# A change to a kernel

A Trainium2 kernel in raw Bass. Each change is traced through the code before it is run; then its result is given, and at the end why.

## The inputs

From the reference program:

~~~python
kernel_name = 'mk_gnn_resnorm_d2_gnn_r8_43d098'
~~~

The reference program's inputs, by name, type and shape:

~~~text
x: float32 [6250, 128]
src: int32 [100000]
dst: int32 [100000]
edge_attr_64: float32 [100000, 64]
edge_weight: float32 [100000]
L0_gnn_Wm: float32 [257, 128]
L0_gnn_bm: float32 [128]
L0_gnn_W1: float32 [256, 128]
L0_gnn_b1: float32 [128]
L0_gnn_W2: float32 [128, 128]
L0_gnn_b2: float32 [128]
L1_gnn_node_att_W: float32 [3, 128, 128]
L1_gnn_rel_att_W: float32 [3, 128, 128]
L1_gnn_rel_att_W1: float32 [3, 64, 128]
L1_gnn_rel_att_b1: float32 [3, 128]
L1_gnn_rel_att_W2: float32 [3, 128]
L1_gnn_rel_att_b2: float32 [3]
L1_gnn_node_fc_W: float32 [128, 128]
L1_gnn_node_fc_b: float32 [128]
L1_gnn_edge_fc_W: float32 [64, 64]
L1_gnn_edge_fc_b: float32 [64]
L1_gnn_out_fc_W: float32 [256, 128]
L1_gnn_out_fc_b: float32 [128]
L1_gnn_gate_W: float32 [128, 1]
L1_gnn_gate_b: float32 [1]
~~~

## The kernel

This version passes the check below. Parts that the changes do not touch are left out, as marked.

~~~python
from collections import namedtuple
from contextlib import ExitStack
import concourse.bass as bass
from concourse import mybir
F32 = mybir.dt.float32
I32 = mybir.dt.int32
BF16 = mybir.dt.bfloat16
F32R = mybir.dt.float32r
ALU = mybir.AluOpType
ACT = mybir.ActivationFunctionType
X = mybir.AxisListType.X
P = 128
N, E, D, DE, M = 6250, 100000, 128, 64, 3
# ... lines 14 to 17 left out
JP = JC * P
GJ = 4
NG = 8
IJ = GJ * NG
TAIL = 4
NBLK = -(-N // P)
CB = 7
CN = CB * P
NCH = NBLK // CB
NP = NBLK * P
# ... lines 28 to 36 left out
G4 = GJ * P
# ... lines 38 to 40 left out
assert MAXIT * IJ + TAIL * GJ <= JP and NBLK == CB * NCH and NT < PAD_DST
# ... lines 42 to 51 left out
    def link(self, ins):
        self.add(ins)
        self.wait()
# ... lines 55 to 70 left out
def tensors(nc, ctx):
# ... lines 72 to 82 left out
    t["iota_c"] = sb("iota_c", [P, NBLK])
    t["end_idx"] = sb("end_idx", [P, NBLK], I32)
    t["tile_of_job"] = sb("tile_of_job", [P, JC], I32)
    t["hT"] = sb("hT", [P, ACCW])
    t["has_n"] = sb("has_n", [P, NBLK])
    t["gate_n"] = sb("gate_n", [P, NBLK])
    t["acc"] = sb("acc", [P, 5, ACCW])
# ... lines 90 to 106 left out
class RunsInput:
    def __init__(self, nc, ctx, new_sems, t):
# ... lines 109 to 112 left out
        self.ca = ca = region(nc, ctx, "b_region", 8190)
        self.cb = cb = Carve(t["acc"][:, 2:5, :].rearrange("p a b -> p (a b)"))
        self.H = cb(HB * ST16 * P).rearrange("p (k f) -> p k f", f=P)
        self.rows = cb(RG * G4).rearrange("p (s j f) -> p s j f", s=RG, j=GJ)
        self.idx, self.wgt, self.rst = ca(EP, I32), ca(EP), ca(EP)
        self.sideI = ca(4, I32)
        self.weT, self.w1, self.be = ca(2 * DE, parts=DE), ca(M * P, parts=DE), ca(1, parts=DE)
# ... lines 120 to 154 left out
def phase_tables(nc, new_sems, t, i, d, runs, block):
    (ld, ldw, cst, ch, stt, peS, peR, pb, bcp, rt, rtc, rw) = new_sems(
# ... lines 157 to 161 left out
    ca = Carve(t["acc"][:, 0:2, :].rearrange("p a b -> p (a b)"))
    v3 = lambda ap, a: ap.rearrange("p (a b) -> p a b", a=a)
    dI = v3(ca(TC * P, I32), TC)
    prevI = v3(ca(TC * P, I32), TC)
    srcI = v3(ca(TC * P, I32), TC)
    rec = v3(ca(TC * TW), TC)
# ... lines 168 to 176 left out
    turned = [ca(G4) for _ in range(2)]
    bank = t["psum"]
# ... lines 179 to 181 left out
    def _(pool):
# ... lines 183 to 187 left out
        c.add(nc.gpsimd.affine_select(out=ident[:, :], in_=ident[:, :], compare_op=ALU.not_equal, fill=1.0,
                                      base=0, pattern=[[-1, P]], channel_multiplier=1))
        c.add(nc.gpsimd.affine_select(out=upper, in_=ones, compare_op=ALU.is_gt, fill=0.0,
                                      base=0, pattern=[[1, P]], channel_multiplier=-1))
# ... lines 192 to 195 left out
        c.add(nc.gpsimd.iota(t["iota_c"][:, :], [[P, NBLK]], base=0, channel_multiplier=1,
# ... lines 197 to 206 left out
    def _(sp):
        def tiles(ap, off):
            return ap[off:off + TC * P * P].rearrange("(c p e) -> p c e", p=P, e=P)
        def store_product(c):
            sp.wait_ge(bcp, c + 1)
            sp.dma_start(d["B"][c * CN:(c + 1) * CN, :].rearrange("(b p) f -> p b f", p=P),
                         v3(bo[c % BB], CB)).then_inc(bst[c % BB], 16)
# ... lines 214 to 228 left out
        sp.wait_ge(ch, CH_REC)
# ... lines 230 to 232 left out
    def tables_chain(dve, c):
# ... lines 234 to 239 left out
        real = v3(cmp, TC)
        c.link(nc.vector.scalar_tensor_tensor(real, dd, float(PAD_DST), dd, ALU.is_lt, ALU.mult))
# ... lines 242 to 248 left out
        c.add(nc.vector.tensor_tensor_scan(kcum[:, 1:TC], ones[:, 0:TC - 1], km[:, 0:TC - 1], 0.0,
                                           ALU.mult, ALU.add))
# ... lines 251 to 274 left out
    def b_products(pe):
# ... lines 276 to 285 left out
        for c in range(NCH):
            if c == 4:
                pe.wait_ge(ch, CH_KM)
# ... lines 289 to 292 left out
    def start_rows(pe):
        pe.wait_ge(ch, CH_NIT)
        for k in range(TC):
            last = nc.tensor.matmul(bank[2 + k // 4][:, k % 4 * P:k % 4 * P + P],
                                    rec[:, k, START:START + 1].to_broadcast([P, P]), ident[:, :],
# ... lines 298 to 338 left out
    return Tables(ch, stt, cst, tables_chain, tile_starts, tiles_of_jobs, b_products, start_rows, raw_turned, raw_products,
                  raw_copies)
Tables = namedtuple("Tables", "ch stt cst tables_chain tile_starts tiles_of_jobs b_products start_rows raw_turned raw_products raw_copies")
# ... lines 342 to 351 left out
    _, v = nc.values_load_multi_w_load_instructions(
        ring[0:1, at:at + count], engines=[eng_type], min_val=0, max_val=N,
        skip_runtime_bounds_check_because="the table's entries are held to at most N when it is made")
# ... lines 355 to 359 left out
def gather_rows(nc, pool, t, table, idx, rows, idx_ready, rows_used, rows_turned, weights_turned, gathered, after_first,
# ... lines 361 to 376 left out
    rest = iterations_but_one(pool, t)
    with pool.Fori(0, rest) as it:
# ... lines 379 to 385 left out
    for q in range(TAIL):
        pool.wait_ge(idx_ready, rest * NG + (NG + q + 1))
        pool.wait_ge(rows_used, rest * NG + (NG + q + 1))
# ... lines 389 to 408 left out
NC4 = -(-NBLK // 4)
def widths(c):
    z = min(4, NBLK - 4 * c)
    return z, z * P
# ... lines 413 to 416 left out
def jobs_of(t):
    return (t["acc"][:, 2:5, :].rearrange("p a b -> p (a b)")[:, JOB_AT:JOB_AT + JC * TW]
            .rearrange("p (a b) -> p a b", a=JC))
def phase_runs(nc, new_sems, t, i, d, runs, tables, jr, block):
    with ExitStack() as ctx:
        (pre, pre2, ch, ex, flg, hse, tm, ra, dt, gc, ohd, sel, cnt, has, fxi, fxd, enT, enc, enb,
         hr, hrc, gd, h1, h1c, h2, h2d, xbd, owp, owc, ows) = new_sems(*["b_" + n for n in (
                "fold_product", "fold_copied", "chain", "extra_chain", "flag_rows",
                "setup_done", "mlp_product", "relu_done", "dots_done", "gates_copied", "owner_marked",
# ... lines 426 to 435 left out
        ca, cb, rows, H = runs.ca, runs.cb, runs.rows, runs.H
# ... lines 437 to 439 left out
        rt = [[c(2 * G4) for _ in range(M)] for c in (cb, other)]
        wgt, rst, dF = runs.wgt, runs.rst, ca(EP + 1)
        dI = rst.bitcast(I32)
        ea = cb(2 * UC * G4).rearrange("p (s e) -> p s e", s=2 * UC)
        gout = [cb(G4) for _ in range(2)]
        wf, w2m = ca(M * P), ca(M * W)
        weT, w1, be, b1, w2, wwb, sideI = runs.weT, runs.w1, runs.be, runs.b1, runs.w2, runs.wwb, runs.sideI
        bf = ca(M)
        side = ca(4)
        mine = ca(NBLK), ca(NBLK)
# ... lines 450 to 452 left out
        cp = ca(2 * NBLK).rearrange("p (a b) -> p a b", a=2)
# ... lines 454 to 456 left out
        total, prev = ca(NBLK), ca(NBLK)
# ... lines 458 to 460 left out
        hrep, G = cb(G4), cb(G4)
        att, rel, o1, o2, wout = runs.att, runs.rel, runs.o1, runs.o2, runs.wout
        xT = t["hT"]
        negH1 = t["acc"][:, 0, :]
        xb = t["acc"][:, 1, 0:NP].rearrange("p (b f) -> p b f", f=P)
        bank, banks = t["psum"], t["banks"]
# ... lines 467 to 478 left out
        def _(pool):
            for g in range(RAW, PG):
                if g >= RG:
                    pool.wait_ge(ch, s_done(GJ * (g - RG) + GJ - 1))
# ... lines 483 to 493 left out
            pool.wait_ge(tables.ch, CH_TJ)
# ... lines 495 to 512 left out
        def _(sp):
            sp.wait_ge(owc, 1)
            sp.dma_start(d["wout"], wout).then_inc(ows, 16)
            for b in range(EP // ST16):
                s = b % HB
                steps = ST16 if b < EP // ST16 - 1 else ST16 // LASTST
                for a in range(0, ST16, steps):
                    sp.wait_ge(ch, r_done(ST16 * b + a + steps - 1))
# ... lines 521 to 523 left out
                if b == X_AT:
                    sp.wait_ge(runs.tables_stored, 2 * 16)
                    sp.wait_ge(tables.stt, 16)
                    sp.wait_ge(tables.ch, CH_TJ)
# ... lines 528 to 532 left out
        def _(pe):
# ... lines 534 to 540 left out
            nc.tensor.matmul(bank[2][:, 0:P], cross.to_broadcast([P, P]), ident[:, :], start=True, stop=True)
            nc.tensor.matmul(bank[2][:, P:2 * P], pen.to_broadcast([P, P]), ident[:, :], start=True, stop=True
# ... lines 543 to 552 left out
            pe.wait_ge(tables.ch, CH_ROWS)
# ... lines 554 to 572 left out
            def dots(u):
# ... lines 574 to 576 left out
                for m in range(M):
                    for h in range(2):
                        last = nc.tensor.matmul(bank[3][h * W:(h + 1) * W, :], w2m[:, m * W:(m + 1) * W],
                                                rt[u % 2][m][:, h * G4:(h + 1) * G4], start=(m == 0), stop=(m == M - 1))
# ... lines 581 to 588 left out
            def hidden_out(c):
                z, n = widths(c)
                pe.wait_ge(h1c, c + 1)
                for k in range(z):
                    last = nc.tensor.matmul(bank[1][:, k * P:(k + 1) * P], negH1[:, c * G4 + k * P:c * G4 + (k + 1) * P],
                                            w2n, start=True, stop=True)
                last.then_inc(h2, 1)
            def shifted_counts():
                pe.wait_ge(cnt, NBLK)
                view = bank[1][:, 0:2 * NBLK].rearrange("p (a b) -> p a b", a=2)
                nc.tensor.matmul(view, t["shift"], cp, start=True, stop=True)
                nc.tensor.matmul(bank[1][0:1, 2 * NBLK:4 * NBLK], ident[:, P - 1:P], cp, start=True, stop=True
                                 ).then_inc(has, 1)
            def node_part(c):
# ... lines 603 to 609 left out
                for k in range(z):
                    nc.tensor.matmul(bank[2][:, k * P:(k + 1) * P],
                                     t["has_n"][:, 4 * c + k:4 * c + k + 1].to_broadcast([P, P]), ident[:, :],
                                     start=True, stop=True)
                nc.tensor.matmul(bank[1][:, 0:n], wd, xT[:, c * G4:c * G4 + n], start=True, stop=True).then_inc(hr, 1)
            def hidden_part(c):
# ... lines 616 to 619 left out
                nc.tensor.matmul(bank[2][:, 0:n], w1a, xT[:, c * G4:c * G4 + n], start=True, stop=False)
                nc.tensor.matmul(bank[2][:, 0:n], w1b, G[:, 0:n], start=False, stop=True).then_inc(h1, 1)
            mlp(0)
            for g in range(PG):
# ... lines 624 to 628 left out
                if 0 <= b < NBLK and off == 0:
# ... lines 630 to 639 left out
            pe.wait_ge(ch, LASTR)
# ... lines 641 to 644 left out
        def _(act):
# ... lines 646 to 653 left out
            def relus(u):
                for m in range(M):
# ... lines 656 to 659 left out
                    nc.scalar.activation(rt[u % 2][m].rearrange("p (h e) -> p h e", h=2),
                                         two(4 + n % 2 * 2, 0, G4), ACT.Relu, bias=bf[:, m:m + 1]).then_inc(ra, 1)
# ... lines 662 to 668 left out
            nc.scalar.activation(wout, bank[3][:, :], ACT.Copy, scale=1.0 / 3.0).then_inc(owc, 1)
            relus(0)
            act.wait_ge(ows, 16)
            for g in range(PG):
# ... lines 673 to 692 left out
                if 0 <= c < NC4 and off == 2:
                    z, n = widths(c)
                    act.wait_ge(h1, c + 1)
                    nc.scalar.activation(negH1[:, c * G4:c * G4 + n], bank[2][:, 0:n], ACT.Identity, bias=nhb1, scale=-1.0
# ... lines 697 to 701 left out
        def _(dve):
            c = Count(dve, ex)
            tc = Count(dve, tables.ch)
# ... lines 705 to 715 left out
            c.add(nc.vector.tensor_tensor(pen, cross, single, ALU.mult))
            c.add(nc.vector.tensor_scalar(scr, dF[:, 0:EP], dF[:, 0:1], 0.0, ALU.is_equal, ALU.add, accum_out=fix))
            c.link(nc.vector.tensor_scalar(rst, rst, -BIG, None, ALU.mult))
            nc.vector.scalar_tensor_tensor(fixI, t["iota_c"][:, 0:1], float(EP), fix, ALU.mult, ALU.add
# ... lines 720 to 730 left out
            c.add(nc.vector.tensor_scalar(nhb1, hb1, -1.0, None, ALU.mult))
            c.link(nc.vector.tensor_scalar(total, t["iota_c"][:, :], t["iota_c"][:, 0:1], None, ALU.subtract))
            c.link(nc.vector.memset(side[0:1, 0:1], -1.0))
            for n in range(2):
                c.add(nc.vector.tensor_scalar(mine[n], total, side[:, 2 * n:2 * n + 1], -1.0, ALU.subtract, ALU.mult))
            dve.wait_ge(pre, 2)
            c.add(nc.vector.tensor_scalar(crossrow, bank[2][:, 0:P], 1.0, BIG, ALU.subtract, ALU.mult))
            c.link(nc.vector.tensor_scalar(penrow, bank[2][:, P:2 * P], 1.0, BIG, ALU.subtract, ALU.mult))
            nc.vector.memset(scr[:, 0:1], 0.0).then_inc(pre2, 1)
            tables.tile_starts(dve, tc)
            def extra(g):
                b, off = divmod(g - MARK_AT, STEP)
                if 0 <= b < NBLK and off == 0:
                    mark_owner(b)
                b, off = divmod(g - COUNT_AT, STEP)
                if 0 <= b < NBLK and off == 0:
# ... lines 747 to 758 left out
            def step(k):
# ... lines 760 to 764 left out
                nc.vector.scalar_tensor_tensor(stepped[:, k % STEPS, :], wwp, wgt[:, k:k + 1], rows[:, s, j, :],
                                               ALU.mult, ALU.add).then_inc(ch, 1)
            def run(k):
# ... lines 768 to 770 left out
                dve.wait_ge(ch, 2 * k + 1)
                n = HB * ST16
                nc.vector.scalar_tensor_tensor(H[:, k % n, :], H[:, (k - 1) % n, :], rst[:, k:k + 1],
                                               stepped[:, k % STEPS, :], ALU.add, ALU.max).then_inc(ch, 1)
            def mark_owner(b):
# ... lines 776 to 778 left out
                nc.vector.scalar_tensor_tensor(oh[b % 2], t["iota_r"][:, :], mine[0][:, b:b + 1], later,
                                               ALU.is_ge, ALU.mult).then_inc(ohd, 1)
# ... lines 781 to 786 left out
            def has_edges():
                dve.wait_ge(cnt, NBLK)
                dve.wait_ge(has, 1)
                c.link(nc.vector.scalar_tensor_tensor(total, cp[:, 0, :], float(EP), cp[:, 1, :], ALU.mult, ALU.add))
                turned = bank[1][:, 0:4 * NBLK].rearrange("p (n a b) -> p n a b", n=2, a=2)
                c.link(nc.vector.tensor_copy(cp, turned[:, 0, :, :]))
                c.link(nc.vector.tensor_tensor(cp[0:1, :, 1:NBLK], cp[0:1, :, 1:NBLK], turned[0:1, 1, :, 0:NBLK - 1],
                                               ALU.add))
                c.link(nc.vector.scalar_tensor_tensor(prev, cp[:, 0, :], float(EP), cp[:, 1, :], ALU.mult, ALU.add))
                c.link(nc.vector.tensor_tensor(t["has_n"][:, :], total, prev, ALU.is_gt))
                nc.vector.scalar_tensor_tensor(total, total, -float(1 + EC), t["has_n"][:, :], ALU.add, ALU.mult
# ... lines 798 to 800 left out
            def part_of_dst(k):
# ... lines 802 to 805 left out
                nc.vector.scalar_tensor_tensor(G[:, 0:n], bank[1][:, 0:n], bm, hrep[:, 0:n], ALU.add, ALU.mult
                                               ).then_inc(gd, 1)
            def bias_x(k):
# ... lines 809 to 811 left out
                nc.vector.tensor_tensor(v, v, b2r.unsqueeze(1).to_broadcast([P, z, P]), ALU.add).then_inc(xbd, 1)
# ... lines 813 to 829 left out
            planes = t["acc"][:, 2:5, :].rearrange("p a b -> p (a b)")
            dve.wait_ge(dt, UNITS)
            nc.vector.memset(planes[:, (JC * M + NBLK) * P:JOB_AT], 0.0)
# ... lines 833 to 843 left out
def phase_nodes0(nc, new_sems, t, i, d, jgs, jr):
    with ExitStack() as ctx:
        (wld, ert, erc, p1, mx, p2, va, ask, root, sh, ln, xt, xtc, hp, hpc, st, ch) = new_sems(*["n_" + n for n in (
                "weights_loaded", "rows_turned", "rows_copied", "hidden_product", "hidden_bounded", "out_product",
                "x_added", "root_asked", "root_done", "shift_done", "normed", "x1_turned", "x1_copied", "h_rows",
# ... lines 849 to 853 left out
        ca = region(nc, ctx, "n_region", 8190)
        cb = Carve(t["acc"][:, 2:5, :].rearrange("p a b -> p (a b)"))
# ... lines 856 to 861 left out
        ends = cb(NBLK * P).rearrange("p (b f) -> p b f", f=P)
        aggT, hid, hrow = ([ca(G4) for _ in range(2)] for _ in range(3))
        v3 = lambda ap: ap.rearrange("p (b f) -> p b f", f=P)
        v, x1 = ([v3(ca(G4)) for _ in range(2)] for _ in range(2))
# ... lines 866 to 873 left out
        negH1 = t["acc"][:, 0, :]
        xb = t["acc"][:, 1, 0:NP].rearrange("p (b f) -> p b f", f=P)
        x1T = t["hT"]
        bank, banks = t["psum"], t["banks"]
# ... lines 878 to 881 left out
        rows_of = lambda ap, c, z: ap[c * G4:c * G4 + z * P, :].rearrange("(b p) f -> p b f", p=P)
        @block.sync
        def _(sp):
# ... lines 885 to 894 left out
            def store_h(c):
                z, n = widths(c)
                sp.wait_ge(hpc, c + 1)
                sp.dma_start(rows_of(d["h"], c, z), v3(hrow[c % 2])[:, 0:z, :]).then_inc(hst[c % 2], 16)
            def store_x1(c):
                z, n = widths(c)
                sp.wait_ge(ln, c + 1)
                sp.dma_start(d["x1"][c, :, 0:n], x1[c % 2][:, 0:z, :].rearrange("p b f -> p (b f)")).then_inc(x1s[c % 2], 16)
# ... lines 903 to 912 left out
        def _(pool):
            for b in range(NBLK):
# ... lines 915 to 921 left out
        def _(pe):
            pe.wait_ge(jb, JOBS_BASE)
            nc.tensor.matmul(bank[4][0:JC, 0:P], base, ident[:, :], start=True, stop=True).then_inc(jt, 1)
            for b, field in ((5, job[:, :, SRC:SRC + P]), (3, rel)):
                if b == 3:
                    pe.wait_ge(jb, JOBS_DONE)
                for half in range(2):
                    for k in range(4):
                        last = nc.tensor.matmul(bank[(b, b + 1 if b == 5 else 7)[half]][:, k * P:(k + 1) * P],
                                                field[:, half * 4 + k, :], ident[:, :], start=True, stop=True)
# ... lines 932 to 941 left out
            def hidden(c):
                z, n = widths(c)
                pe.wait_ge(erc, c + 1)
                if c:
                    pe.wait_ge(mx, c)
                nc.tensor.matmul(bank[2][:, 0:n], w1b, aggT[c % 2][:, 0:n], start=True, stop=True).then_inc(p1, 1)
            def out(c):
                z, n = widths(c)
                pe.wait_ge(mx, c + 1)
                if c == 0:
                    pe.wait_ge(jrc, 2)
                if c >= 2:
                    pe.wait_ge(va, c - 1)
# ... lines 955 to 958 left out
            def turn_x1(c):
                z, n = widths(c)
                pe.wait_ge(ln, c + 1)
# ... lines 962 to 965 left out
                for k in range(z):
                    last = nc.tensor.transpose(bank[4][:, k * P:(k + 1) * P], x1[c % 2][:, k, :], ident[:, :])
# ... lines 968 to 989 left out
        def _(act):
            for half in range(2):
                act.wait_ge(jt, 4 + half)
                nc.scalar.activation(t["rel_col"][:, half * 512:half * 512 + 512], bank[(3, 7)[half]][:, :], ACT.Copy
                                     ).then_inc(jrc, 1)
            act.wait_ge(wld, 5 * 16)
            act.wait_ge(st, 1)
# ... lines 997 to 1002 left out
            def square_root(c):
                z, n = widths(c)
                act.wait_ge(ask, c + 1)
                nc.scalar.activation(std[c % 2][:, 0:z], mv[c % 2][:, 0:z, 1], ACT.Sqrt, bias=eps).then_inc(root, 1)
            def norm(c):
                z, n = widths(c)
                act.wait_ge(sh, c + 1)
# ... lines 1010 to 1012 left out
                for k in range(z):
                    last = nc.scalar.activation(x1[c % 2][:, k, :], v[c % 2][:, k, :], ACT.Identity,
                                                bias=nmean[c % 2][:, k:k + 1], scale=std[c % 2][:, k:k + 1])
                last.then_inc(ln, 1)
            def copy_x1(c):
                z, n = widths(c)
                act.wait_ge(xt, c + 1)
                nc.scalar.activation(x1T[:, c * G4:c * G4 + n], bank[4][:, 0:n], ACT.Copy).then_inc(xtc, 1)
# ... lines 1021 to 1029 left out
        def _(dve):
            c_ = Count(dve, ch)
            nc.vector.memset(eps, EPS).then_inc(st, 1)
            nc.vector.memset(t["hT"][:, NP:ACCW], 0.0).then_inc(st, 1)
# ... lines 1034 to 1036 left out
            b_.link(nc.vector.scalar_tensor_tensor(base, tmp8, float(W), job[:, :, FIRST], ALU.mult, ALU.add))
            b_.link(nc.vector.tensor_scalar(base, base, float(N), None, ALU.min))
            assert b_.n == JOBS_BASE
            b_.link(nc.vector.tensor_tensor(rel, job[:, :, DST:DST + P],
                                            base.unsqueeze(2).to_broadcast([P, JC, P]), ALU.subtract))
            b_.link(nc.vector.tensor_tensor(linked, jnum, job[:, :, START], ALU.is_equal))
            b_.link(nc.vector.scalar_tensor_tensor(linked, job[:, :, ST], 1.0, linked, ALU.subtract, ALU.mult))
            b_.add(nc.vector.tensor_scalar(linkt[:, :, 0], linked, 1.0, BIG, ALU.add, ALU.mult))
            b_.add(nc.vector.tensor_scalar(linkt[:, :, 1], rel[:, :, P - 1], 0.0, BIG, ALU.not_equal, ALU.mult))
# ... lines 1046 to 1048 left out
            for half in range(2):
                dve.wait_ge(jt, 2 + half)
                nc.vector.tensor_copy(t["src_col"][:, half * 512:half * 512 + 512], bank[5 + half][:, :]).then_inc(jcp, 1)
            dve.wait_ge(wld, 5 * 16)
            def bound_hidden(c):
# ... lines 1054 to 1057 left out
                nc.vector.tensor_tensor(hid[c % 2][:, 0:n], bank[2][:, 0:n], negH1[:, c * G4:c * G4 + n], ALU.max
                                        ).then_inc(mx, 1)
            def stats_of(c):
                z, n = widths(c)
                dve.wait_ge(p2, c + 1)
                if c >= 2:
                    dve.wait_ge(ln, c - 1)
                nc.vector.tensor_tensor(v[c % 2][:, 0:z, :], blocks_view(OUT[c % 2], 0, z), xb[:, 4 * c:4 * c + z, :],
                                        ALU.add).then_inc(va, 1)
                dve.wait_ge(va, c + 1)
                for k in range(z):
                    c_.add(nc.vector.bn_stats(stats[c % 2][:, k, :], v[c % 2][:, k, :]))
                c_.wait()
                for k in range(z):
                    last = nc.vector.bn_aggr(mv[c % 2][:, k, :], stats[c % 2][:, k, :])
                last.then_inc(ask, 1)
            def shift(c):
                z, n = widths(c)
                dve.wait_ge(root, c + 1)
                c_.link(nc.vector.reciprocal(std[c % 2][:, 0:z], std[c % 2][:, 0:z]))
                nc.vector.scalar_tensor_tensor(nmean[c % 2][:, 0:z], mv[c % 2][:, 0:z, 0], -1.0, std[c % 2][:, 0:z],
                                               ALU.mult, ALU.mult).then_inc(sh, 1)
            def copy_h_rows(c):
# ... lines 1081 to 1086 left out
                if z == 4:
                    nc.vector.tensor_copy(gate.rearrange("p (a b) -> p a b", a=2), H[:, :, :, P])
                    last = nc.vector.tensor_tensor(to, H[:, :, :, 0:P],
                                                   fcbr.unsqueeze(1).unsqueeze(1).to_broadcast([P, 2, 2, P]), ALU.add)
                else:
                    nc.vector.tensor_copy(gate, H[:, 0, 0:z, P])
                    last = nc.vector.tensor_tensor(to[:, 0, 0:z, :], H[:, 0, 0:z, 0:P],
                                                   fcbr.unsqueeze(1).to_broadcast([P, z, P]), ALU.add)
# ... lines 1095 to 1107 left out
def one_hot(nc, t, table, col, out):
    rel = table[:, bass.ds(col, GJ)].unsqueeze(2).to_broadcast([P, GJ, W])
    return nc.vector.tensor_tensor(out, t["iota_w"][:, :].unsqueeze(1).to_broadcast([P, GJ, W]), rel, ALU.is_equal)
def gates_by_job(t):
    return (t["acc"][:, 2:5, :].rearrange("p a b -> p (a b)")[:, 0:JC * M * P]
            .rearrange("p (c m e) -> p c m e", c=JC, m=M))
def phase_edges(nc, new_sems, t, i, d, jgs):
    with ExitStack() as ctx:
        (zero, idxr, gt, tp, hc, wn, sT, pn, mn, sl, lkp, vv, rf, ex, fa, pt, wt, bw, ohs, res, pwl, owl, rpd, hcp, hcc, gsd, ug, ad, sc, ch) = new_sems(
            *["d_" + n for n in (
                "zeroed", "idx_ready", "gates_turned", "rows_turned", "rows_copied", "windows_copied", "scores", "penalty", "lowest",
                "picks", "links_picked", "bounds_spread", "reference", "exp_done", "factor_done", "weights_turned",
                "weights_copied", "gate_weights", "one_hot", "rescaled", "fc_loaded", "out_weights_loaded", "carried_reference", "h_columns", "h_columns_copied", "gates_done", "sums", "windows_added", "scan_chain", "chain")])
        gat = new_sems.kept(*[f"d_gathered{q}" for q in range(NG)])
        rl = new_sems("d_rel_of_first_half_loaded", "d_rel_of_last_half_loaded")
        lk, = new_sems("d_links_loaded")
        bl = new_sems(*[f"d_bases_loaded{k}" for k in range(NG // 2)])
        ca = region(nc, ctx, "d_region", 9588)
# ... lines 1126 to 1128 left out
        hs = [ca(G4) for _ in range(2)]
# ... lines 1130 to 1143 left out
        blk = ca(GJ)
        start = ca(16)
        bank, banks = t["psum"], t["banks"]
        TURNED, SCORES, WEIGHTS, BOUNDS = bank[0], bank[1], bank[2], bank[3]
        ident, pick = t["ident"], t["pick"]
        acc = t["acc"]
# ... lines 1150 to 1156 left out
        half = NG // 2
        assert TAIL == half
# ... lines 1159 to 1178 left out
        def _(sp):
# ... lines 1180 to 1184 left out
            def load_rel(it, h):
                sp.wait_ge(rf, it * NG + (half * (h + 1) - NG + CREDIT))
                hold(sp)
                sp.dma_start(relr[:, half * h:half * (h + 1), :].rearrange("p s e -> p (s e)"),
                             d["rel"][:, bass.ds(it * (NG * P) + half * h * P, half * P)].unsqueeze(1)
                             .to_broadcast([GJ, W, half * P])).then_inc(rl[h], 16)
# ... lines 1191 to 1204 left out
            sp.wait_ge(rl[0], nit * 16 + 16)
            sp.wait_ge(rl[1], nit * 16)
# ... lines 1207 to 1215 left out
        def _(pe):
# ... lines 1217 to 1223 left out
            for c in range(NC4):
# ... lines 1225 to 1227 left out
                nc.tensor.matmul(bank[5 + c % 2][:, 0:n], fc, t["hT"][:, c * G4:c * G4 + n], start=True, stop=True
# ... lines 1229 to 1246 left out
            def spread(it, q):
# ... lines 1248 to 1250 left out
                nc.tensor.matmul(BOUNDS[:, 0:8], vals[q % 2][:, 8:9].to_broadcast([P, P]), sel[q % 2][:, 0:8],
# ... lines 1252 to 1256 left out
            def sums(it, q):
# ... lines 1258 to 1268 left out
            def group(it, q, end):
# ... lines 1270 to 1277 left out
                if q >= 0:
                    sums(it, q)
            over_groups(pe, group)
        @block.scalar
        def _(act):
            act.wait_ge(pwl, 3 * 16)
            for s, b in enumerate(GATE_BANKS):
                m, half = s // 2, s % 2
                act.wait_ge(gt, s + 1)
                nc.scalar.activation(t["gate_col"][:, m, half * 512:half * 512 + 512], bank[b][:, :], ACT.Sigmoid,
                                     bias=gb2[:, m:m + 1]).then_inc(gsd, 1)
            for c in range(NC4):
                z, n = widths(c)
                act.wait_ge(hcp, c + 1)
                nc.scalar.activation(t["hT"][:, c * G4:c * G4 + n], bank[5 + c % 2][:, 0:n], ACT.Identity, bias=fcb
# ... lines 1293 to 1298 left out
            def copy_rows(it, q):
                act.wait_ge(tp, it * NG + (q + 1 + CREDIT))
                act.wait_ge(sT, it * NG + (q - 2 + 1 + CREDIT))
                nc.scalar.activation(hs[q % 2], TURNED, ACT.Copy, scale=-1.0).then_inc(hc, 1)
# ... lines 1303 to 1317 left out
            def rescale(it, q):
# ... lines 1319 to 1323 left out
                w = acc[0:1, 4, bass.ds(base[0], 1)]
                nc.scalar.activation(w, w, ACT.Copy, scale=fac[q % 4][0:1, :]).then_inc(res, 1)
                w = acc[:, 0, bass.ds(base[0], 1)]
                nc.scalar.activation(w, w, ACT.Copy, scale=fac[q % 4]).then_inc(res, 1)
            def penalty(it, q):
                s = q % NG
                act.wait_ge(rl[s // (NG // 2)], it * 16 + 16 * lap(q))
                act.wait_ge(mn, it * NG + (q - 2 + 1 + CREDIT))
                nc.scalar.activation(pen[q % 2], relr[:, s, :], ACT.Square, bias=wneg, scale=ROOT).then_inc(pn, 1)
# ... lines 1333 to 1337 left out
            def weigh(it, q):
                act.wait_ge(rf, it * NG + (q + 1 + CREDIT))
                act.wait_ge(pt, it * NG + (q - 2 + 1 + CREDIT))
                nc.scalar.activation(PT[q % 2], low[q % 2], ACT.Exp, bias=ref[q % 2], scale=-1.0).then_inc(ex, 1)
# ... lines 1342 to 1345 left out
                nc.scalar.activation(fac[q % 4], rp[q % 2], ACT.Exp, bias=vals[q % 2][:, 0:1], scale=-1.0
# ... lines 1347 to 1362 left out
        def _(dve):
            c = Count(dve, ch)
# ... lines 1365 to 1372 left out
            c.link(nc.vector.tensor_scalar(blk, t["iota_r"][:, 0:GJ], jcol, None, ALU.is_equal))
            for s in range(2):
                c.add(nc.vector.scalar_tensor_tensor(sel[s][:, 0:8:2], wcol.to_broadcast([P, GJ]), 0.0, blk,
                                                     ALU.is_equal, ALU.mult))
                c.add(nc.vector.memset(sel[s][:, 8:9], 1.0))
            c.link(nc.vector.tensor_scalar(wneg, wcol, -ROOT, None, ALU.mult))
            nc.vector.memset(acc[:, 0:2, :], 0.0).then_inc(zero, 1)
            planes = acc[:, 2:5, :].rearrange("p a b -> p (a b)")
            nc.vector.memset(planes[:, JOB_AT:JOB_AT + JC * TW], 0.0).then_inc(zero, 1)
            dve.wait_ge(gt, 2 * M)
            nc.vector.memset(planes[:, 0:(JC * M + NBLK) * P], 0.0).then_inc(zero, 1)
            dve.wait_ge(zero, 3)
            dve.wait_ge(gsd, 2 * M + 1)
            def lowest(it, q):
                dve.wait_ge(sT, it * NG + (q + 1 + CREDIT))
                dve.wait_ge(pn, it * NG + (q + 1 + CREDIT))
                dve.wait_ge(ex, it * NG + (q - 2 + 1 + CREDIT))
                dve.wait_ge(vv, it * NG + (q - 2 + 1 + CREDIT))
                dve.wait_ge(rf, it * NG + (q - 2 + 1 + CREDIT))
                hold(dve)
                nc.vector.tensor_tensor_reduce(low[q % 2], pen[q % 2], SCORES[:, 0:P], 1.0, BIG * 0.5,
                                               ALU.add, ALU.min, vals[q % 2][:, 8:9]).then_inc(mn, 1)
            def picks(it, q):
                s = q % NG
                dve.wait_ge(rl[s // (NG // 2)], it * 16 + 16 * lap(q))
                dve.wait_ge(vv, it * NG + (q - 2 + 1 + CREDIT))
                nc.vector.scalar_tensor_tensor(sel[q % 2][:, 1:9:2], relr[:, s, P - 1:P].to_broadcast([P, GJ]), wcol,
                                               blk, ALU.is_equal, ALU.mult).then_inc(sl, 1)
            def gate_weights(it, q):
                col = it * IJ + q * GJ
                dve.wait_ge(ug, it * NG + (q - 2 + 1 + CREDIT))
                dve.wait_ge(bw, it * NG + (q - 1 + 1 + CREDIT))
                one_hot(nc, t, t["rel_col"], col, oh).then_inc(ohs, 1)
                dve.wait_ge(ohs, it * NG + (q + 1))
                nc.vector.tensor_tensor(
                    wts[q % 2][:, :, 1:4, :], oh.unsqueeze(2).to_broadcast([P, GJ, M, W]),
                    t["gate_col"][:, :, bass.ds(col, GJ)].rearrange("p m j -> p j m").unsqueeze(3)
                    .to_broadcast([P, GJ, M, W]), ALU.mult).then_inc(bw, 1)
            PER = 3
            def references(it, q):
                s, a, b = q % NG, q % 2, (q - 1) % 2
                cc = Count(dve, sc, it * (NG * PER) + q * PER)
                dve.wait_ge(vv, it * NG + (q + 1 + CREDIT))
                dve.wait_ge(fa, it * NG + (q - 1 + 1 + CREDIT))
                dve.wait_ge(rf, it * NG + (q - 1 + 1 + CREDIT))
                dve.wait_ge(lkp, it * NG + (q + 1))
                cc.add(nc.vector.tensor_scalar(selpen[a], sel[a], -BIG, BIG, ALU.mult, ALU.add))
                cc.link(nc.vector.tensor_tensor_scan(fwd, lnk[a][:, 0:8], BOUNDS[:, 0:8], vals[b][:, 7:8],
                                                     ALU.add, ALU.min))
                cc.link(nc.vector.tensor_tensor_scan(vals[a][:, 0:8][:, ::-1], lnk[a][:, 1:9][:, ::-1],
                                                     fwd[:, ::-1], BIG, ALU.add, ALU.min))
                hold(dve)
                nc.vector.tensor_tensor_reduce(selpen[a], vals[a], selpen[a], 1.0, BIG * 0.5, ALU.add, ALU.min,
                                               ref[a]).then_inc(rf, 1)
            two_bases = []
            def add_windows(it, q):
                if q % 2 == 0:
                    dve.wait_ge(bl[q % NG // 2], it * 16 + 16 * lap(q))
                    hold(dve)
                    two_bases[:] = group_bases(nc, bases, mybir.EngineType.DVE, q, 2 * GJ)
                base = two_bases[q % 2 * GJ:(q % 2 + 1) * GJ]
                at = it * (NG * GJ) + (q + CREDIT) * GJ
                dve.wait_ge(res, it * (2 * NG) + 2 * (q + 1))
                dve.wait_ge(ug, it * NG + (q + 1 + CREDIT))
                for j in range(GJ):
                    if j:
                        dve.wait_ge(ad, at + j)
                    w = acc[:, :, bass.ds(base[j], W)]
                    nc.vector.tensor_tensor(w, w, UZ[q % 2][:, :, j, :], ALU.add).then_inc(ad, 1)
            def next_indices(it, q):
                s = q % NG * GJ
                for k in range(half):
                    dve.wait_ge(gat[q % NG + k], it * 64 + 64 * lap(q))
                hold(dve)
                nc.vector.tensor_copy(idx[:, s:s + half * GJ],
                                      t["src_col"][:, bass.ds(it * IJ + (q * GJ + IJ), half * GJ)]).then_inc(idxr, half)
            def group(it, q, end):
                if 0 <= q + 3 < end:
                    lowest(it, q + 3)
                    picks(it, q + 3)
                if 0 <= q + 1 < end:
                    gate_weights(it, q + 1)
                if 0 <= q + 2 < end:
                    references(it, q + 2)
                if q % half == 0 and 0 <= q < end - NG:
                    next_indices(it, q)
                if q >= 0:
                    add_windows(it, q)
# ... lines 1461 to 1469 stand in the diff
        ca = region(nc, ctx, "g_region", 7000)
        K = 1 + M
        w, ob, gb = t["wout"], t["outb"], t["gb"]
        eps = ca(1)
        gate, cu, chh, cx = (ca(NBLK) for _ in range(4))
        rz = ca(K * NBLK).rearrange("p (b k) -> p b k", k=K)
# ... lines 1476 to 1482 stand in the diff
        std, nmean = ([ca(4) for _ in range(2)] for _ in range(2))
        bank = t["psum"]
        ident = t["ident"]
        acc = t["acc"]
        block = ctx.enter_context(nc.Block(no_gpsimd_drain=True))
        rows_of = lambda ap, c, z: ap[c * G4:c * G4 + z * P, :].rearrange("(b p) f -> p b f", p=P)
        col = lambda ap, c, z: ap[:, 4 * c:4 * c + z].unsqueeze(2).to_broadcast([P, z, P])
        def bank_of(c, b, k):
            return bank[c % 2 * 4 + b][:, k * P:(k + 1) * P]
        @block.sync
        def _(sp):
            def load(c):
                z, n = widths(c)
                if c >= 3:
                    sp.wait_ge(va, c - 2)
                sp.dma_start(h[c % 3][:, 0:z, :], rows_of(d["h"], c, z)).then_inc(hl[c % 3], 16)
                sp.dma_start(x1[c % 3][:, 0:z, :].rearrange("p b f -> p (b f)"), d["x1"][c, :, 0:n]).then_inc(hl[c % 3], 16)
            for c in range(3):
                load(c)
            for c in range(NC4):
                z, n = widths(c)
                if c + 3 < NC4:
                    load(c + 3)
                sp.wait_ge(ln, c + 1)
                sp.dma_start(rows_of(out, c, z), y[c % 2][:, 0:z, :]).then_inc(ost[c % 2], 16)
            for s in range(2):
                sp.wait_ge(ost[s], 16 * len(range(s, NC4, 2)))
# ... lines 1510 to 1533 stand in the diff
                z, n = widths(c)
                if c == 1:
                    pe.wait_ge(zr, 2)
                if c >= 2:
                    pe.wait_ge(pm, c - 1)
                for b in range(z):
# ... lines 1540 to 1546 stand in the diff
                    last = nc.tensor.transpose(to[:, K * b:K * (b + 1)], acc[0:K, 4, b * P:(b + 1) * P], ident[0:K, 0:K])
                last.then_inc(zt, 1)
            turn_sums(bank[6], 0, 4)
            products(0)
            turn_sums(bank[7], 4, NBLK)
            for c in range(1, NC4):
                products(c)
        @block.scalar
        def _(act):
            nc.scalar.activation(gate, t["gate_n"][:, :], ACT.Sigmoid, bias=gb).then_inc(gs, 1)
            act.wait_ge(st, 1)
            def scale(c):
                z, n = widths(c)
# ... lines 1560 to 1566 stand in the diff
                last.then_inc(sa, 1)
            def scale_h(c):
                z, n = widths(c)
                s = c % 3
                act.wait_ge(cf, 1)
                act.wait_ge(hl[s], 32 * (c // 3 + 1))
# ... lines 1573 to 1587 stand in the diff
                nc.scalar.activation(std[c % 2][:, 0:z], mv[c % 2][:, 0:z, 1], ACT.Sqrt, bias=eps).then_inc(root, 1)
            def norm(c):
                z, n = widths(c)
                act.wait_ge(sh, c + 1)
                if c >= 2:
                    act.wait_ge(ost[c % 2], 16 * (c // 2))
                for k in range(z):
                    last = nc.scalar.activation(y[c % 2][:, k, :], v[c % 2][:, k, :], ACT.Identity,
                                                bias=nmean[c % 2][:, k:k + 1], scale=std[c % 2][:, k:k + 1])
                last.then_inc(ln, 1)
            for n in range(-2, NC4 + 1):
                if 0 <= n - 1 < NC4:
# ... lines 1600 to 1632 stand in the diff
                    for b in range(z):
                        if before:
                            h_.wait(before[b])
                        last = nc.vector.scalar_tensor_tensor(to[:, b, :], bank_of(c, b, k), rz[:, 4 * c + b, k:k + 1],
                                                              to[:, b, :], ALU.mult, ALU.add)
                        if k < K - 1:
                            done.append(h_.add(last))
# ... lines 1640 to 1651 stand in the diff
                c_.wait()
                for k in range(z):
                    last = nc.vector.bn_aggr(mv[c % 2][:, k, :], stats[c % 2][:, k, :])
                last.then_inc(ask, 1)
            def shift(c):
                z, n = widths(c)
                dve.wait_ge(root, c + 1)
                c_.link(nc.vector.reciprocal(std[c % 2][:, 0:z], std[c % 2][:, 0:z]))
                nc.vector.scalar_tensor_tensor(nmean[c % 2][:, 0:z], mv[c % 2][:, 0:z, 0], -1.0, std[c % 2][:, 0:z],
                                               ALU.mult, ALU.mult).then_inc(sh, 1)
            for n in range(-1, NC4 + 1):
                if 0 <= n + 1 < NC4:
                    join(n + 1)
                if 0 <= n - 1 < NC4:
                    shift(n - 1)
                if 0 <= n < NC4:
                    stats_of(n)
def build(nc, i, out):
    def dram(name, shape, dt=F32):
        return nc.dram_tensor("d_" + name, shape, dt).ap()
    d = dict(tiles=dram("tiles", [TC * P, TW]), B=dram("src_product", [NP, P]),
             runs=dram("runs", [EC + 1, P]),
             base=dram("base", [JP], I32), gates=dram("gates", [JP, M * P]),
             wout=dram("wout", [P, (1 + M) * P]),
             x1=dram("x1", [NC4, P, G4]), h=dram("h", [NP, P]), rel=dram("rel", [GJ, JP * P // GJ]), link=dram("link", [2 * JP], BF16))
    new_sems = Semaphores(nc)
    with ExitStack() as ctx:
        t = tensors(nc, ctx)
        with ExitStack() as early:
            runs = RunsInput(nc, early, new_sems, t)
            jr, = new_sems.kept("jobs_gathered")
            block = early.enter_context(nc.Block(no_gpsimd_drain=True))
            tables = phase_tables(nc, new_sems, t, i, d, runs, block)
            phase_runs(nc, new_sems, t, i, d, runs, tables, jr, block)
        new_sems.phase_over()
        jgs, = new_sems.kept("gates_gathered")
        phase_nodes0(nc, new_sems, t, i, d, jgs, jr)
        new_sems.phase_over()
        phase_edges(nc, new_sems, t, i, d, jgs)
        new_sems.phase_over()
        phase_nodes1(nc, new_sems, t, i, d, out)
def kernel(x, src, dst, edge_attr_64, edge_weight, L0_gnn_Wm, L0_gnn_bm, L0_gnn_W1, L0_gnn_b1, L0_gnn_W2, L0_gnn_b2,
           L1_gnn_node_att_W, L1_gnn_rel_att_W, L1_gnn_rel_att_W1, L1_gnn_rel_att_b1, L1_gnn_rel_att_W2,
           L1_gnn_rel_att_b2, L1_gnn_node_fc_W, L1_gnn_node_fc_b, L1_gnn_edge_fc_W, L1_gnn_edge_fc_b,
           L1_gnn_out_fc_W, L1_gnn_out_fc_b, L1_gnn_gate_W, L1_gnn_gate_b):
    import numpy as np
    import concourse.bacc as bacc
    from concourse.bass_utils import run_bass_kernel_spmd
    a = lambda v: np.ascontiguousarray(v)
    f32, i32 = np.float32, np.int32
    pad = TC * P * P - E
    col = lambda v: a(v).reshape(-1, 1)
    ea = np.concatenate([a(edge_attr_64), np.zeros((NEC * NE * G4 - E, DE), f32)])
    arrays = dict(
        dst=np.concatenate([np.full(1, -1, i32), a(dst), np.full(pad + 1, PAD_DST, i32)]),
        src=np.concatenate([a(src), np.zeros(pad, i32)]),
        w=np.concatenate([a(edge_weight), np.zeros(pad, f32)]),
        xn=np.concatenate([a(x), np.zeros((NP - N, D), f32)]),
        xT=a(np.concatenate([a(x), np.zeros((NP - N, D), f32)]).T),
        xrow=a(np.concatenate([a(x), np.zeros((NP - N, D), f32)]).reshape(NBLK, P, D).transpose(1, 0, 2).reshape(P, NBLK * D)),
        ea8=a(ea.reshape(NEC, UC, 2, G4, DE).transpose(0, 2, 4, 1, 3).reshape(NEC, P, UC * G4)),
        Wm=a(L0_gnn_Wm), bm=col(L0_gnn_bm), ww=a(L0_gnn_Wm)[2 * D], W1=a(L0_gnn_W1), b1=col(L0_gnn_b1), W2=a(L0_gnn_W2), b2v=a(L0_gnn_b2),
        weT=a(np.asarray(L1_gnn_edge_fc_W).T), be=col(L1_gnn_edge_fc_b), w1=a(L1_gnn_rel_att_W1),
        b1T=a(np.asarray(L1_gnn_rel_att_b1).T), w2T=a(np.asarray(L1_gnn_rel_att_W2).T), b2=a(L1_gnn_rel_att_b2),
        fc=a(L1_gnn_node_fc_W), fcb=col(L1_gnn_node_fc_b), fcbv=a(L1_gnn_node_fc_b),
        attT=a(np.asarray(L1_gnn_node_att_W).transpose(0, 2, 1)),
        relT=a(np.asarray(L1_gnn_rel_att_W).transpose(0, 2, 1)),
        outW=a(L1_gnn_out_fc_W), outb=a(L1_gnn_out_fc_b), gw=a(L1_gnn_gate_W), gb=a(L1_gnn_gate_b))
    nc = bacc.Bacc("TRN2", target_bir_lowering=False, num_devices=1)
    i = {k: nc.dram_tensor(k, v.shape, mybir.dt.from_np(v.dtype), kind="ExternalInput").ap() for k, v in arrays.items()}
    out = nc.dram_tensor("out", [NP, D], F32, kind="ExternalOutput").ap()
    build(nc, i, out)
    r = run_bass_kernel_spmd(nc, [arrays], core_ids=[0])
    return r.results[0]["out"][:N]
~~~

## The check

Each version is built for the chip and then run in the instruction-level simulator with its race detector on. The run must end, and the outputs must be finite and agree with the reference within bounds. A version can fail by a data race, a semaphore race, a deadlock, NaN or inf, wrong values, a read of memory that it has not written, or a refusal by the build. The simulator fills memory that was never written with NaN and refuses most reads of bytes that still belong to an earlier tile.

## Change 1, to the kernel above

~~~diff
--- before.py
+++ after.py
@@ -1461,9 +1461,9 @@
             over_groups(dve, group)
 def phase_nodes1(nc, new_sems, t, i, d, out):
     with ExitStack() as ctx:
-        (zt, zr, gs, cf, pr, sa, bi, pm, rl, hm, va, ask, root, sh, ln, xm, mx, st, half, ch) = new_sems(*["g_" + n for n in (
+        (zt, zr, gs, cf, pr, sa, pm, hm, va, ask, root, sh, ln, xm, mx, st, half, ch) = new_sems(*["g_" + n for n in (
             "sums_turned", "sums_inverted", "gate", "coefficients", "products",
-            "scaled", "bias_added", "products_joined", "relu_done", "h_scaled", "rest_added", "root_asked",
+            "scaled", "products_joined", "h_scaled", "rest_added", "root_asked",
             "root_done", "shift_done", "normed", "x1_scaled", "mixed", "eps", "third_joined", "chain")])
         hl = new_sems(*[f"g_h_loaded{s}" for s in range(3)])
         ost = new_sems("g_even_stored", "g_odd_stored")
@@ -1476,7 +1476,7 @@
         cb = Carve(t["hT"][:, :])
         v3 = lambda ap: ap.rearrange("p (b f) -> p b f", f=P)
         h, x1 = ([v3(cb(G4)) for _ in range(3)] for _ in range(2))
-        sA, r, v = ([v3(ca(G4)) for _ in range(2)] for _ in range(3))
+        sA, v = ([v3(ca(G4)) for _ in range(2)] for _ in range(2))
         y = [v3(cb(G4)) for _ in range(2)]
         stats = [ca(4 * 6).rearrange("p (b s) -> p b s", b=4) for _ in range(2)]
         mv = [ca(4 * 2).rearrange("p (b s) -> p b s", b=4) for _ in range(2)]
@@ -1510,24 +1510,28 @@
         @block.gpsimd
         def _(pool):
             pool.wait_ge(cf, 1)
-            for n in range(-2, NC4 - 1):
-                if n + 1 >= 0:
-                    c, s = n + 1, (n + 1) % 3
-                    z, _ = widths(c)
-                    pool.wait_ge(hl[s], 32 * (c // 3 + 1))
-                    nc.gpsimd.tensor_tensor(x1[s][:, 0:z, :], x1[s][:, 0:z, :], col(cx, c, z), ALU.mult).then_inc(xm, 1)
+            def rest(c):
+                z, _ = widths(c)
+                s = c % 3
+                pool.wait_ge(hl[s], 32 * (c // 3 + 1))
+                nc.gpsimd.tensor_tensor(x1[s][:, 0:z, :], x1[s][:, 0:z, :], col(cx, c, z), ALU.mult).then_inc(xm, 1)
+                pool.wait_ge(xm, c + 1)
+                pool.wait_ge(hm, c + 1)
+                nc.gpsimd.tensor_tensor(h[s][:, 0:z, :], h[s][:, 0:z, :], x1[s][:, 0:z, :], ALU.add).then_inc(mx, 1)
+            def add_rest(c):
+                z, _ = widths(c)
+                pool.wait_ge(pm, c + 1)
+                pool.wait_ge(mx, c + 1)
+                if c >= 2:
+                    pool.wait_ge(ln, c - 1)
+                nc.gpsimd.scalar_tensor_tensor(v[c % 2][:, 0:z, :], sA[c % 2][:, 0:z, :], 0.0, h[c % 3][:, 0:z, :],
+                                               ALU.max, ALU.add).then_inc(va, 1)
+            rest(0)
+            rest(1)
+            for n in range(NC4):
+                add_rest(n)
                 if n + 2 < NC4:
-                    c = n + 2
-                    z, _ = widths(c)
-                    pool.wait_ge(sa, c + 1)
-                    nc.gpsimd.tensor_tensor(sA[c % 2][:, 0:z, :], sA[c % 2][:, 0:z, :],
-                                            ob.unsqueeze(1).to_broadcast([P, z, P]), ALU.add).then_inc(bi, 1)
-                if n + 1 >= 0:
-                    c, s = n + 1, (n + 1) % 3
-                    z, _ = widths(c)
-                    pool.wait_ge(xm, c + 1)
-                    pool.wait_ge(hm, c + 1)
-                    nc.gpsimd.tensor_tensor(h[s][:, 0:z, :], h[s][:, 0:z, :], x1[s][:, 0:z, :], ALU.add).then_inc(mx, 1)
+                    rest(n + 2)
         @block.tensor
         def _(pe):
             def products(c):
@@ -1540,7 +1544,9 @@
                     blk = slice((4 * c + b) * P, (4 * c + b + 1) * P)
                     for k in range(K):
                         last = nc.tensor.matmul(bank_of(c, b, k), acc[:, k, blk], w[:, k * P:(k + 1) * P],
-                                                start=True, stop=True)
+                                                start=True, stop=k > 0)
+                        if k == 0:
+                            nc.tensor.matmul(bank_of(c, b, 0), acc[0:1, 4, blk], ob[0:1, :], start=False, stop=True)
                 last.then_inc(pr, 1)
             def turn_sums(to, a, z):
                 for b in range(a, z):
@@ -1560,7 +1566,7 @@
                 act.wait_ge(pr, c + 1)
                 act.wait_ge(zr, min(c + 1, 2))
                 if c >= 2:
-                    act.wait_ge(rl, c - 1)
+                    act.wait_ge(va, c - 1)
                 for b in range(z):
                     last = nc.scalar.activation(sA[c % 2][:, b, :], bank_of(c, b, 0), ACT.Copy,
                                                 scale=rz[:, 4 * c + b, 0:1])
@@ -1573,15 +1579,6 @@
                 for b in range(z):
                     last = nc.scalar.activation(h[s][:, b, :], h[s][:, b, :], ACT.Copy, scale=chh[:, 4 * c + b:4 * c + b + 1])
                 last.then_inc(hm, 1)
-            def relu(c):
-                z, n = widths(c)
-                act.wait_ge(pm, c + 1)
-                if c >= 2:
-                    act.wait_ge(va, c - 1)
-                for k in range(z):
-                    last = nc.scalar.activation(r[c % 2][:, k, :], sA[c % 2][:, k, :], ACT.Relu,
-                                                scale=cu[:, 4 * c + k:4 * c + k + 1])
-                last.then_inc(rl, 1)
             def square_root(c):
                 z, n = widths(c)
                 act.wait_ge(ask, c + 1)
@@ -1600,33 +1597,35 @@
                     square_root(n - 1)
                 if n + 2 < NC4:
                     scale(n + 2)
-                if 0 <= n + 1 < NC4:
-                    scale_h(n + 1)
-                    relu(n + 1)
+                    scale_h(n + 2)
                 if 0 <= n - 1 < NC4:
                     norm(n - 1)
         @block.vector
         def _(dve):
             c_ = Count(dve, ch)
             nc.vector.memset(eps, EPS).then_inc(st, 1)
-            dve.wait_ge(zt, 1)
-            sums = [bank[n][:, 0:K * NBLK].rearrange("p (b k) -> p b k", k=K) for n in (6, 7)]
-            c_.link(nc.vector.tensor_scalar(rz[:, 0:4, :], sums[0][:, 0:4, :], 0.5, None, ALU.max))
-            nc.vector.reciprocal(rz[:, 0:4, :], rz[:, 0:4, :]).then_inc(zr, 1)
             dve.wait_ge(gs, 1)
             c_.link(nc.vector.tensor_tensor(cu, gate, t["has_n"][:, :], ALU.mult))
             c_.add(nc.vector.tensor_tensor(chh, gate, cu, ALU.subtract))
             c_.add(nc.vector.tensor_scalar(cx, gate, -1.0, 2.0, ALU.mult, ALU.add))
             c_.wait()
             nc.vector.memset(stats[0][:, 0, :], 0.0).then_inc(cf, 1)
+            dve.wait_ge(zt, 1)
+            sums = [bank[n][:, 0:K * NBLK].rearrange("p (b k) -> p b k", k=K) for n in (6, 7)]
+            c_.link(nc.vector.tensor_scalar(rz[:, 0:4, :], sums[0][:, 0:4, :], 0.5, None, ALU.max))
+            c_.link(nc.vector.reciprocal(rz[:, 0:4, :], rz[:, 0:4, :]))
+            nc.vector.tensor_tensor(rz[:, 0:4, :], rz[:, 0:4, :], cu[:, 0:4].unsqueeze(2).to_broadcast([P, 4, K]), ALU.mult
+                                    ).then_inc(zr, 1)
             dve.wait_ge(zt, 2)
             c_.link(nc.vector.tensor_scalar(rz[:, 4:NBLK, :], sums[1][:, 4:NBLK, :], 0.5, None, ALU.max))
-            nc.vector.reciprocal(rz[:, 4:NBLK, :], rz[:, 4:NBLK, :]).then_inc(zr, 1)
+            c_.link(nc.vector.reciprocal(rz[:, 4:NBLK, :], rz[:, 4:NBLK, :]))
+            nc.vector.tensor_tensor(rz[:, 4:NBLK, :], rz[:, 4:NBLK, :],
+                                    cu[:, 4:NBLK].unsqueeze(2).to_broadcast([P, NBLK - 4, K]), ALU.mult).then_inc(zr, 1)
             dve.wait_ge(zr, 2)
             h_ = Count(dve, half)
             def join(c):
                 z, n = widths(c)
-                dve.wait_ge(bi, c + 1)
+                dve.wait_ge(sa, c + 1)
                 for k in range(1, K):
                     to, before = sA[c % 2], done if k > 1 else None
                     done = []
@@ -1640,12 +1639,6 @@
                 last.then_inc(pm, 1)
             def stats_of(c):
                 z, n = widths(c)
-                dve.wait_ge(rl, c + 1)
-                dve.wait_ge(mx, c + 1)
-                if c >= 2:
-                    dve.wait_ge(ln, c - 1)
-                nc.vector.tensor_tensor(v[c % 2][:, 0:z, :], r[c % 2][:, 0:z, :], h[c % 3][:, 0:z, :], ALU.add
-                                        ).then_inc(va, 1)
                 dve.wait_ge(va, c + 1)
                 for k in range(z):
                     c_.add(nc.vector.bn_stats(stats[c % 2][:, k, :], v[c % 2][:, k, :]))
~~~

### Trace

1. The diff, in order.
   - Semaphores: `bi` and `rl` leave the tuple and `"bias_added"`, `"relu_done"` leave the strings.
   - Buffers: `r` goes, `sA` and `v` stay.
   - Pool: the bias add into `sA` goes. `rest(c)` makes `x1`, then `h`; `add_rest(c)` writes `v` and increments `va`.
   - PE: the k = 0 product gets `stop=False`, followed by a one-row matmul of `acc[0:1, 4, blk]` and `ob[0:1, :]`.
   - ACT: `scale` waits on `va`; `relu` goes; `scale_h` runs one block earlier.
   - DVE: `cu`, `chh`, `cx` move ahead of `rz`; `rz` is multiplied by `cu`; `join` waits on `sa`; `stats_of` loses the add and three waits.

2. Names. The tuple has zt zr gs cf pr sa pm hm va ask root sh ln xm mx st half ch, which is 18. The strings run 5 + 5 + 8 = 18, in matching order. All uses of `bi`, `rl` and `r` in this phase stand in removed lines. Two G4 tiles fewer in the region, so space shrinks.

3. Is the algebra kept? Before, the output was `max(cu*(P0/z0 + ob + sum Pk/zk), 0)`. Now bank column 0 holds P0 + z0*ob, because `turn_sums` shows that row 0 of plane 4 becomes `rz` column k = 0. With `rz` = cu/max(z, 0.5), the first term is cu*(P0 + z0*ob)/max(z0, 0.5). This equals the old one where z0 ≥ 0.5. A node with no edges has `has_n` = 0, so cu = 0 and both forms give 0. A node with edges has its lowest score weighed as exp of about 0, so z0 is about 1 or more. The gate is a sigmoid, so cu is not negative and the maximum with 0 after scaling is the same. The values agree up to rounding.

4. Does the accumulation group hold? For b = 0, c = 0, the first matmul on `bank[0][:, 0:128]` clears the bits of bank 0 and sets those of columns 0–127. The one-row matmul with `start=False` follows at once and adds. Only then does k = 1 start in columns 128–255 and clear the bits again. The Trainium skill's PSUM page says that this clears bits, not data, so the finished sum remains. `last` is the k = 3 product of the last block; the TensorE page says that matmuls complete in program order, so `pr` covers the one-row matmul too.

5. Operands of the one-row matmul. Both start at partition 0 with one partition, and the output is [128, 128] in one bank. `ob` was used with `unsqueeze(1).to_broadcast([P, z, P])`, so it is a [128, 128] access whose rows all carry the bias; row 0 holds it. Plane 4 row 0 was already read by `turn_sums` without a further wait, and is written in the earlier phase. Those bytes are ready.

6. PSUM banks around `rz`. `turn_sums` fills banks 6 and 7, `products(0)` banks 0–3, and `products(1)` banks 4–7 after `zr` ≥ 2. Each `zr` increment now sits on the `cu` multiply, later than the read of `sums`, with `c_.link` between maximum, reciprocal and multiply. `cu` is linked before `chh`. ACT's `scale(0)` waits for `zr` ≥ 1 and takes columns 0–3; `scale(1)` waits for 2. No partial `rz` is read.

7. Moving the `gs` wait ahead of `zt`: ACT issues the gate sigmoid first, without a wait on DVE, so this cannot cycle.

8. `sA` reuse. `scale(c)` for c = 2 waits `va` ≥ 1, that is `add_rest(0)`, the last reader of `sA[0]`. `join(c)` waits `sa` ≥ c + 1, and `add_rest(c)` waits `pm` ≥ c + 1. For c = 12 the wait is `va` ≥ 11, which is `add_rest(10)`, same slot. The removed bias add formerly stood between `scale` and `join`; the direct `sa` wait replaces it. Also `products(c)` waits `pm` ≥ c - 1, and `pm` follows `sa`, so ACT's bank read is over.

9. `v` reuse. `add_rest(2)` waits `ln` ≥ 1. `norm(0)` follows `sh`, `root` and `ask`, so the statistics of block 0 have also read `v[0]`. `stats_of(2)` lost its own `ln` wait: `stats[0]` and `mv[0]` are rewritten after `va` ≥ 3, and that increment follows Pool's `ln` ≥ 1. The order survives through Pool. `nmean` is covered the same way.

10. `h` and `x1` reuse. `rest(c)` waits on `hl`, then `xm` ≥ c + 1 and `hm` ≥ c + 1 before the add; `add_rest(c)` waits `mx` ≥ c + 1. The GPSIMD page warns that consecutive Pool instructions are no barrier between cores; these waits are present. `load(3)` waits `va` ≥ 1, which follows all reads of `h[0]` and `x1[0]`. `scale_h(3)` waits `hl[0]` ≥ 64, reached only after both reloads.

11. Does the earlier `scale_h` close a cycle? NC4 = 13.
   - ACT n = -2 and -1: `scale(0)`, `scale_h(0)`, `scale(1)`, `scale_h(1)`. Pool's `rest(0)` and `rest(1)` then run, and `add_rest(0)` after `join(0)`.
   - ACT n = 0: `scale(2)` needs `pr` ≥ 3 (through `pm` ≥ 1) and `va` ≥ 1; both come. `scale_h(2)` frees `rest(2)`, then `add_rest(1)`.
   - ACT n = 1: `square_root(0)` needs `stats_of(0)`; DVE runs it after `join(1)`. `scale(3)` needs `va` ≥ 2. `scale_h(3)` needs `load(3)`, which needs only `va` ≥ 1. `norm(0)` needs `shift(0)`, after `join(2)`, whose `sa` ≥ 3 is there.

12. Middle and end. At ACT n = 5, `scale_h(7)` needs `load(7)`: SP passes `ln` ≥ 4 first, and `norm(3)` ran at n = 4; it then needs `va` ≥ 5, while `scale(7)` just before needs `va` ≥ 6. `add_rest(5)` follows `rest(6)`, whose `hm` ≥ 7 came at n = 4, and needs `ln` ≥ 4. At n = 10 come `scale(12)` and `scale_h(12)`, with z = 1; Pool ends with `rest(12)`, `add_rest(11)`, `add_rest(12)` with `ln` ≥ 11 from `norm(10)` at n = 11. No cycle.

13. Is `nc.gpsimd.scalar_tensor_tensor` legal? All its operands lie in SBUF, fp32, with shapes [128, z, 128]; PSUM is untouched. The Trainium skill does not say whether Pool has this form. Nothing printed refuses it, but this stays a residual doubt.

14. Weighing. No race, cycle or value change was found. The riskiest new access is Pool's write of `v[c % 2]`, closed by `pool.wait_ge(ln, c - 1)`, together with the overwrite of `sA` closed by `act.wait_ge(va, c - 1)`. The remaining risk is a build refusal of the new Pool instruction. The forecast is a pass.

Verdict before the run: it passes the check (chance of passing: 82 in 100).

### Result

The version was refused by the build.

~~~text
ValueError: I-16210: Engine Pool is invalid for TensorScalarPtr instruction. Must be DVE. A scalar_tensor_tensor runs only on the Vector engine (DVE), and the compiler refuses the program. Use nc.vector.scalar_tensor_tensor
  line 1685, in build: phase_nodes1(nc, new_sems, t, i, d, out)
  line 1510, in phase_nodes1: @block.gpsimd
  line 1532, in _: add_rest(n)
  line 1527, in add_rest: nc.gpsimd.scalar_tensor_tensor(v[c % 2][:, 0:z, :], sA[c % 2][:, 0:z, :], 0.0, h[c % 3][:, 0:z, :],
~~~

## Trying a fix

The message says that a `scalar_tensor_tensor`, built as a TensorScalarPtr instruction, runs only on DVE. Line 1527 is the new call in `add_rest`, reached from `add_rest(n)` at line 1532; step 13 doubted this form but let it stand. The change set the fault off by giving the maximum with 0 and the addition of `h` to Pool in one instruction. Every other printed Pool compute line is a `tensor_tensor`, an `affine_select` or an `iota`, so none needs mending. The repair can issue the same operation on DVE, behind the same waits on `pm`, `mx` and `ln`. `stats_of` is the place: DVE made `v` there before the change and reads it next. Pool then keeps only `rest(c)`, while the removed bias add and `relu` stay removed.

~~~diff
--- before.py
+++ after.py
@@ -1519,18 +1519,6 @@
                 pool.wait_ge(hm, c + 1)
                 nc.gpsimd.tensor_tensor(h[s][:, 0:z, :], h[s][:, 0:z, :], x1[s][:, 0:z, :], ALU.add).then_inc(mx, 1)
-            def add_rest(c):
-                z, _ = widths(c)
-                pool.wait_ge(pm, c + 1)
-                pool.wait_ge(mx, c + 1)
-                if c >= 2:
-                    pool.wait_ge(ln, c - 1)
-                nc.gpsimd.scalar_tensor_tensor(v[c % 2][:, 0:z, :], sA[c % 2][:, 0:z, :], 0.0, h[c % 3][:, 0:z, :],
-                                               ALU.max, ALU.add).then_inc(va, 1)
-            rest(0)
-            rest(1)
-            for n in range(NC4):
-                add_rest(n)
-                if n + 2 < NC4:
-                    rest(n + 2)
+            for c in range(NC4):
+                rest(c)
         @block.tensor
         def _(pe):
@@ -1640,4 +1628,10 @@
             def stats_of(c):
                 z, n = widths(c)
+                dve.wait_ge(pm, c + 1)
+                dve.wait_ge(mx, c + 1)
+                if c >= 2:
+                    dve.wait_ge(ln, c - 1)
+                nc.vector.scalar_tensor_tensor(v[c % 2][:, 0:z, :], sA[c % 2][:, 0:z, :], 0.0, h[c % 3][:, 0:z, :],
+                                               ALU.max, ALU.add).then_inc(va, 1)
                 dve.wait_ge(va, c + 1)
                 for k in range(z):
~~~

The refused form leaves Pool, and `va` still follows the last reads of `sA`, `h` and `x1`. `stats_of(n)` needs `join(n)`, `scale_h(n)` and `norm(n - 2)`, all issued early enough; ACT's `scale(n + 2)` waits for `va` only after `square_root(n - 1)` has released DVE's `shift(n - 1)`. No cycle appears. The build stopped before PE's block, so a fault in the one-row matmul could still show. A pass is likely. Chance of passing: 83 in 100.

The patched version passed the check.

The run confirms that the DVE form builds, and that the one-row matmul and the new order of waits pass; the patched version was not run on a chip. The patch cures the fault: the refused instruction is gone, and max(sA, 0) + h still reaches `v`. It gives up the move of that last addition to Pool, which now runs `rest(c)` alone, while the bias add and `relu` stay removed.

## Why change 1 failed

The rule that decides the case comes from the builder's message: a `scalar_tensor_tensor` may be issued on DVE alone, so neither operand memory, shapes nor waits could save the call, and nothing was simulated. Before the change the maximum was ACT's `ACT.Relu` in `relu(c)` and the addition a plain `nc.vector.tensor_tensor` in `stats_of`, so Pool was never given the fused form.

On a chip. The build refuses this version, so no program exists and nothing reaches a chip.

The trace in hindsight. Step 13 went wrong. It asked the right question, "Is `nc.gpsimd.scalar_tensor_tensor` legal?", tested memory, dtype and shape, and left the engine open: "Nothing printed refuses it". Step 14 then named Pool's write of `v[c % 2]` the riskiest new access, put the opcode last, as "remaining risk", and forecast a pass, which was wrong.

The printed code did give a warning: every other printed `scalar_tensor_tensor` is an `nc.vector` call, while Pool's printed compute calls are `tensor_tensor`, `iota` and `affine_select`. The change was the first printed use of that form on Pool, which called for more than a residual doubt.

Step 10's claim that `add_rest(c)` waits on `mx` holds, and the patched version keeps that wait, now on DVE in `stats_of`. Steps 3 and 4, on the bias matmul and the `cu` factor, concern lines that the patched version keeps.

To carry over. When a change issues an instruction on another engine, check that the builder accepts that instruction there, apart from whether its operands are legal: `scalar_tensor_tensor` is DVE only, while the plain `tensor_tensor` calls of `rest(c)`, with `ALU.mult` and `ALU.add`, build on Pool.
